# A change to a kernel

A Trainium2 kernel in raw Bass. Each change is traced through the code before it is run; then its result is given, and at the end why.

## The inputs

The reference program's inputs, by name, type and shape:

~~~text
L0_attn_x: float32 [4, 1024, 128]
L0_attn_qkv_w: float32 [384, 128]
L0_attn_qkv_b: float32 [384]
L0_attn_out_w: float32 [128, 128]
L0_attn_out_b: float32 [128]
L0_ffn_ws1: float32 [128, 128]
L0_ffn_bs1: float32 [128]
L0_ffn_ws2: float32 [128, 128]
L0_ffn_bs2: float32 [128]
L0_ffn_We1: float32 [31, 128, 128]
L0_ffn_Be1: float32 [31, 128]
L0_ffn_We2: float32 [31, 128, 128]
L0_ffn_Be2: float32 [31, 128]
L0_ffn_Wr: float32 [128, 31]
L0_ffn_br: float32 [31]
~~~

## The kernel

This version passes the check below. Parts that the changes do not touch are left out, as marked.

~~~python
from contextlib import ExitStack
import concourse.bass as bass
from concourse import mybir
F32 = mybir.dt.float32
BF16 = mybir.dt.bfloat16
I32 = mybir.dt.int32
U32 = mybir.dt.uint32
ALU = mybir.AluOpType
ACT = mybir.ActivationFunctionType
AXX = mybir.AxisListType.X
P = 128
LN_EPS = 1e-5
# ... lines 13 to 15 left out
def macaron_kernel(nc, x_in, qkv_w, qkv_b, out_w, out_b, ws1, bs1, ws2, bs2,
                   we1, be1, we2, be2, wr, br, out):
    BATCH, SEQ, D = x_in.shape
# ... lines 19 to 22 left out
    TILES = BATCH * SEQ // P
    GROUPS = 2
    GT = TILES // GROUPS
    BT = SEQ // P
    QUADS = GT // 4
# ... lines 28 to 47 left out
    with ExitStack() as ctx:
        def sb(name, shape, dt=F32):
            return ctx.enter_context(nc.sbuf_tensor(name, shape, dt))
        def sem(name):
            return ctx.enter_context(nc.semaphore(name))
        bank = [ctx.enter_context(nc.psum_tensor(f"bank{i}", [P, 512], F32)) for i in range(8)]
        experts = sb("experts", [P, E, W_COLS])
        be1_rows = sb("be1_rows", [E, F])
        be2_aug = sb("be2_aug", [P, 4, D])
        wr_sb = sb("wr_sb", [P, E])
        br_all = sb("br_all", [P, E])
        ws1_sb = sb("ws1_sb", [P, F])
        ws2_sb = sb("ws2_sb", [P, D])
        bs1_col = sb("bs1_col", [P, 1])
        attn_wT = sb("attn_wT", [P, 4, D])
        bias_parts = sb("bias_parts", [1, 3, 4 * D], BF16)
        bias3 = sb("bias3", [3, 4 * D], BF16)
        ident = sb("ident", [P, P])
        tri = sb("tri", [P, P])
        before = sb("before", [P, P], BF16)
        ones = sb("ones", [P, P], BF16)
        head_mask = sb("head_mask", [P, HEADS, HA])
        expert_ids = sb("expert_ids", [P, E], BF16)
        row_id = sb("row_id", [P, 1])
        x = sb("x", [P, TILES, D])
        xn = sb("xn", [P, TILES, D])
        xnT = sb("xnT", [P, GT * P])
        sharedT = sb("sharedT", [P, GT * P])
        def norm_buffers(name, n):
            return [sb(f"{name}_stats", [P, n, 6])] + [
                sb(f"{name}_{what}", [P, n], I32 if what == "bits" else F32)
# ... lines 79 to 85 stand in the diff
        logits = sb("logits", [P, GT, RP])
        probs = sb("probs", [P, GT, RP])
        row_max = sb("row_max", [P, GT])
        row_sum = sb("row_sum", [P, GT])
        top = sb("top", [P, GT, 8])
        top_id = sb("top_id", [P, GT, 8], U32)
        top_idf = sb("top_idf", [P, GT, TOPK], BF16)
        one_hot = sb("one_hot", [P, GT, TOPK, E], BF16)
        hot_slots = sb("hot_slots", [P, GT, TOPK, E])
        chosen_a = sb("chosen_a", [P, GT, E], BF16)
        chosen = sb("chosen", [P, GT, E], BF16)
        gates = sb("gates", [P, GT, RP])
        gatesT = sb("gatesT", [P, QUADS, P])
        half_gate = sb("half_gate", [P, TILES, TOPK])
        count_i = sb("count_i", [P, E], I32)
        count_t = sb("count_t", [P, E], I32)
        run_tiles = sb("run_tiles", [P, E])
        run_end = sb("run_end", [P, E])
        run_base = sb("run_base", [P, E])
        zero_row = sb("zero_row", [P, E])
        slot_of = sb("slot_of", [P, GT, E])
        slot_f = sb("slot_f", [P, GT, TOPK])
        slots = sb("slots", [P, TILES, TOPK], U32)
        ended = sb("ended", [P, E])
        tile_expert = sb("tile_expert", [P, 1])
# ... lines 111 to 127 left out
        kv = w_ring[:].rearrange("p r u w -> p (r u w)")[:, 0:2 * HEADS * HA * HD].rearrange(
            "p (b h e d) -> p b h e d", b=2, e=HA, d=HD)
        weighed = hot_slots[:].rearrange("p t k e -> p (t k e)")[:, 0:HEADS * HA * HD].rearrange(
            "p (h e d) -> p h e d", e=HA, d=HD)
        num_den = sb("num_den", [P, HEADS, HA])
        den = sb("den", [P, HEADS])
        den_inv = sb("den_inv", [P, HEADS])
        attn_o = sb("attn_o", [P, D])
        q_oT = sb("q_oT", [P, 2, P])
        state = sb("state", [P, HEADS * HA])
        x_loaded = [sem(f"x_loaded{g}") for g in range(GROUPS)]
        x_early_loaded = sem("x_early_loaded")
        wr_loaded = sem("wr_loaded")
        router_w_loaded = sem("router_w_loaded")
        attn_w_loaded = sem("attn_w_loaded")
        experts_loaded = sem("experts_loaded")
        bias_split = sem("bias_split")
        bias_loaded = sem("bias_loaded")
        zeros_made = sem("zeros_made")
        slots_zeroed = [sem(f"slots_zeroed{g}") for g in range(GROUPS)]
        consts_made = sem("consts_made")
        pool_step = sem("pool_step")
        dve_step = sem("dve_step")
        w_transposed = sem("w_transposed")
        xn_ready = sem("xn_ready")
# ... lines 153 to 159 stand in the diff
        chosen_ready = sem("chosen_ready")
        gates_ready = sem("gates_ready")
        counts_done = sem("counts_done")
        ranks_done = sem("ranks_done")
        slots_ready = sem("slots_ready")
        tile_expert_ready = sem("tile_expert_ready")
        expert_row_done = sem("expert_row_done")
        shared_h_done = sem("shared_h_done")
        sharedT_ready = sem("sharedT_ready")
        gates_transposed = sem("gates_transposed")
        gatesT_ready = sem("gatesT_ready")
        shared_out_done = sem("shared_out_done")
        shared_out_read = sem("shared_out_read")
        router_done = sem("router_done")
        xs_scattered = [sem(f"xs_scattered{g}") for g in range(GROUPS)]
        xs_loaded = [sem(f"xs_loaded{r}") for r in range(RING)]
        xs_transposed = sem("xs_transposed")
        xsT_ready = sem("xsT_ready")
        weights_copied = sem("weights_copied")
        h_done = sem("h_done")
        hT_ready = sem("hT_ready")
        y_done = sem("y_done")
        ys_ready = sem("ys_ready")
        ys_stored = [sem(f"ys_stored{r}") for r in range(RING)]
        y_gathered = [sem(f"y_gathered{r}") for r in range(2)]
# ... lines 185 to 192 left out
        kv_ready = sem("kv_ready")
        kv_ready_pool = sem("kv_ready_pool")
        sums_done = sem("sums_done")
        sums_read = sem("sums_read")
        state_done = sem("state_done")
        state_ready = sem("state_ready")
# ... lines 199 to 212 left out
        def chunk_steps(eng, q, step):
# ... lines 214 to 217 left out
            with eng.Fori(0, loops) as i:
# ... lines 219 to 221 left out
                step(first + c, 0, False, c == CHUNKS - 1)
        def of_chunk(chunks, c, i):
            if isinstance(i, int):
                return chunks[:, c + RING * i, :, :]
            return chunks[:, bass.ds(i * RING + c, 1), :, :].rearrange("p c u d -> p (c u) d")
        def wait_chunks(eng, semaphore, n, i, each=1):
            if isinstance(i, int):
                if n + RING * i > 0:
                    eng.wait_ge(semaphore, each * (n + RING * i))
            else:
                eng.wait_ge(semaphore, i * (RING * each) + each * n)
        def normed_by_act(q, j):
            return j % 2 == 1 or (q >= GROUPS and j < EARLY_QUADS)
        def xn_count(q, j):
            return sum(normed_by_act(p, i) == normed_by_act(q, j)
                       for p in range(q + 1) for i in range(QUADS) if p < q or i <= j)
        def norm_count(q, early=False):
            return sum(1 if p == 1 else 2 for p in range(q + 1)) - (1 if early else 0)
        def xnT_bank(q, j):
            return bank[0 if q >= GROUPS and j <= EARLY_QUADS else j % 2]
        def softmax_parts(q):
            parts = [(0, GT)] if q == 1 else [(0, EARLY), (EARLY, GT)]
            before = sum(1 if p == 1 else 2 for p in range(q))
            return [(a, b, before + i + 1) for i, (a, b) in enumerate(parts)]
# ... lines 246 to 252 stand in the diff
                eng.wait_ge(sums_done, CUTS * (n - 1))
# ... lines 254 to 266 stand in the diff
            def load(dst, src, done):
                sp.dma_start(dst, src).then_inc(done, 16)
            def zero_slots(g):
                sp.dma_start(xs_rows[g].rearrange("(t p) d -> p t d", p=P),
                             zeros.unsqueeze(1).broadcast_to([P, SLOT_TILES, D])).then_inc(slots_zeroed[g], 16)
            load(x[:, 0:EARLY, :], x_tok[:, 0:EARLY, :], x_early_loaded)
            load(wr_sb[:], wr, wr_loaded)
            load(x[:, EARLY:GT, :], x_tok[:, EARLY:GT, :], x_loaded[0])
            load(br_all[:], br.unsqueeze(0).broadcast_to([P, E]), router_w_loaded)
            load(ws1_sb[:], ws1, router_w_loaded)
            load(ws2_sb[:], ws2, router_w_loaded)
            load(bs1_col[:], bs1.unsqueeze(1), router_w_loaded)
            load(be1_rows[:], be1, router_w_loaded)
            load(attn_rows[:, 0:3, :], qkv_w.rearrange("(c p) d -> p c d", p=P), attn_w_loaded)
            load(attn_rows[:, 3, :], out_w, attn_w_loaded)
            load(bias_row[:, 0:3 * D], qkv_b.unsqueeze(0), attn_w_loaded)
            load(bias_row[:, 3 * D:4 * D], out_b.unsqueeze(0), attn_w_loaded)
            sp.wait_ge(zeros_made, 2)
            for j in range(4):
                load(be2_aug[RP * j:RP * j + E, j, :], be2, router_w_loaded)
                load(be2_aug[RP * j + E:RP * j + RP, j, :], bs2.unsqueeze(0), router_w_loaded)
            load(x[:, GT:2 * GT, :], x_tok[:, GT:2 * GT, :], x_loaded[1])
            zero_slots(0)
            load(experts[:, :, 0:F], we1.rearrange("e d f -> d e f"), experts_loaded)
            load(experts[:, :, F:2 * F], we2.rearrange("e f d -> f e d"), experts_loaded)
# ... lines 292 to 315 left out
        def _(pool):
# ... lines 317 to 341 left out
            pool.affine_select(out=head_mask[:], in_=head_mask[:], compare_op=ALU.is_ge, fill=0.0, base=HD - 1,
                               pattern=[[HD, HEADS], [0, HA]], channel_multiplier=-1).then_inc(consts_made, 1)
            def scatter(q, row):
                g, t, k = q % GROUPS, row // TOPK, row % TOPK
                if row == 0:
                    pool.wait_ge(slots_zeroed[g], 16)
                for i, (a, b) in enumerate(SLOT_PARTS):
                    if row == TOPK * a:
                        pool.wait_ge(slots_ready, len(SLOT_PARTS) * q + i + 1)
                n = g * GT + t
                pool.indirect_dma_start(xs_rows[g], bass.IndirectOffsetOnAxis(slots[:, n, k:k + 1], 0),
                                        xn[:, n, :], None).then_inc(xs_scattered[g], 16)
            def gather(q, row):
                g, t, k = q % GROUPS, row // TOPK, row % TOPK
                if row == 0:
                    for r, n in enumerate(stored_before((q + 1) * CHUNKS)):
                        pool.wait_ge(ys_stored[r], 16 * n)
                n = q * QUADS + t // 4
                if row % (4 * TOPK) == 0 and n >= 2:
                    pool.wait_ge(y_gathered[n % 2], 16 * 4 * TOPK * (n // 2))
                pool.indirect_dma_start(y_tok[:, g * GT + t, k, :], None, ys_rows[g],
                                        bass.IndirectOffsetOnAxis(slots[:, g * GT + t, k:k + 1], 0)
                                        ).then_inc(y_gathered[n % 2], 16)
            for move, q in ((scatter, 0), (scatter, 1), (gather, 0)):
                for row in range(GT * TOPK):
# ... lines 367 to 373 stand in the diff
                for row in range(MOVES * GT, GT * TOPK):
                    move(q, row)
            for move, q in ((scatter, GROUPS + 1), (gather, GROUPS), (gather, GROUPS + 1)):
                for row in range(GT * TOPK):
                    move(q, row)
        @block.scalar
        def _(act):
            def copy(dst, src):
                return act.activation(dst, src, ACT.Copy)
            def normed(g, j):
                n = g * QUADS + j
                act.wait_ge(norm_ready, n + 1)
                if n >= 1:
                    act.wait_ge(xa_transposed, n)
                for i in range(4):
                    ins = act.activation(xa[:, i, :], x[:, g * GT + 4 * j + i, :], ACT.Identity,
                                         bias=shift4[:, i:i + 1], scale=rstd4[:, i:i + 1])
                ins.then_inc(xa_ready, 1)
            def turned(g, j):
                n = g * QUADS + j
                act.wait_ge(xa_transposed, n + 1)
                if n == 0:
                    for r in range(RING):
                        act.wait_ge(ys_stored[r], 16 * stored_before(GROUPS * CHUNKS)[r])
                copy(xaT[:, n % 2, :], bank[0][:]).then_inc(xaT_ready, 1)
# ... lines 399 to 410 left out
            def group_rows(q, j, rows):
                for t in [4 * j + i for i in rows]:
                    n = (q % GROUPS) * GT + t
                    ins = act.activation(xn[:, n, :], x[:, n, :], ACT.Identity,
# ... lines 415 to 422 left out
            def route(q):
                g = q % GROUPS
                if q == 0:
                    act.wait_ge(group_norm_ready, norm_count(q, early=True))
                    for j in range(EARLY_QUADS):
                        if normed_by_act(q, j):
                            group_rows(q, j, range(4)).then_inc(xn_ready_act, 1)
# ... lines 430 to 435 left out
                for j in range(early, QUADS):
                    if normed_by_act(q, j):
                        group_rows(q, j, range(4)).then_inc(xn_ready_act, 1)
# ... lines 439 to 487 left out
            def attend(g):
# ... lines 489 to 498 left out
                def early_rows(k):
                    q = GROUPS + g
                    if 0 <= k < 2 * EARLY_QUADS:
# ... lines 502 to 505 left out
                        if k % 2:
                            ins.then_inc(xn_ready_act, 1)
# ... lines 508 to 538 left out
        def _(pe):
            pe.wait_ge(consts_made, 1)
            def quad(g, j):
                n = g * QUADS + j
                pe.wait_ge(xa_ready, n + 1)
                if n >= 1:
                    pe.wait_ge(xaT_ready, n)
                for i in range(4):
                    ins = pe.transpose(bank[0][:, i * P:(i + 1) * P], xa[:, i, :], ident[:])
                ins.then_inc(xa_transposed, 1)
# ... lines 549 to 558 left out
            def turn_group(q, j):
                pe.wait_ge(xn_ready_act if normed_by_act(q, j) else xn_ready, xn_count(q, j))
# ... lines 561 to 566 left out
                for i in range(4):
                    ins = pe.transpose(xnT_bank(q, j)[:, i * P:(i + 1) * P],
                                       xn[:, (q % GROUPS) * GT + 4 * j + i, :], ident[:])
                ins.then_inc(xn_transposed, 1)
            def route(q):
# ... lines 572 to 588 left out
                for j in range(early, QUADS):
                    turn_group(q, j)
                ins = group_logits(4 * early, GT)
                ins.then_inc(logits_done, 1)
                if q == 0:
                    pe.wait_ge(attn_w_loaded, 16 * N_ATTN_W)
                    pe.wait_ge(router_w_loaded, 16 * N_ROUTER_W)
                    pe.transpose(bank[3][:, 0:E], be1_rows[:], ident[0:E, 0:E])
                    for c in range(4):
                        ins = pe.transpose(bank[2][:, c * P:(c + 1) * P], attn_rows[:, c, :], ident[:])
                    ins.then_inc(w_transposed, 1)
                def shared_h(j):
                    if j >= 2:
                        pe.wait_ge(sharedT_ready, q * QUADS + j - 1)
                    pe.matmul(bank[j % 2][:], ws1_sb[:], xnT[:, 512 * j:512 * j + 512],
                              start=True, stop=True).then_inc(shared_h_done, 1)
                def shared_out(j):
                    pe.wait_ge(sharedT_ready, q * QUADS + j + 1)
                    for i in range(4):
                        t = 4 * j + i
                        pe.matmul(bank[2 + j][:, i * P:(i + 1) * P], sharedT[:, t * P:(t + 1) * P], ws2_sb[:],
                                  start=i == 0, stop=False, skip_group_check=True)
                shared_h(0)
                shared_h(1)
                if q == 0:
# ... lines 614 to 627 stand in the diff
                ins.then_inc(counts_done, 1)
                pe.matmul(bank[7][:, 0:GT * E], before[:], chosen[:].rearrange("p t e -> p (t e)"),
                          start=True, stop=False, skip_group_check=True)
                for s in range(1, GT):
# ... lines 632 to 637 stand in the diff
                    pe.wait_ge(xaT_ready, QUADS + 1)
                for j in range(QUADS):
                    ins = pe.transpose(bank[0][:, j * P:(j + 1) * P],
                                       gates[:, 4 * j:4 * j + 4, :].rearrange("p t e -> p (t e)"), ident[:])
                ins.then_inc(gates_transposed, 1)
# ... lines 643 to 651 stand in the diff
                for j in range(QUADS):
                    for i in range(4):
                        ins = pe.matmul(bank[2 + j][:, i * P:(i + 1) * P], gatesT[:, j, :], be2_aug[:, i, :],
# ... lines 655 to 661 stand in the diff
                    wait_chunks(pe, xsT_ready, C - 1, i)
                    for u in range(CH):
                        ins = pe.transpose(bank[C % 2][:, u * P:(u + 1) * P], xs_in[:, r, u, :], ident[:])
                    ins.then_inc(xs_transposed, 1)
                def down(C, i):
                    wait_chunks(pe, hT_ready, C + 1, i)
                    wait_chunks(pe, ys_ready, C - 1, i)
                    for u in range(CH):
                        ins = pe.matmul(bank[4 + C % 2][:, u * P:(u + 1) * P], hT[:, C % 2, u * P:(u + 1) * P],
                                        w_ring[:, C % RING, u, F:2 * F], start=True, stop=True)
                    ins.then_inc(y_done, 1)
                def step(C, i, head, tail):
                    if head:
                        transposes(C, i)
                    if not tail:
                        transposes(C + 1, i)
                    wait_chunks(pe, xsT_ready, C + 1, i)
                    wait_chunks(pe, weights_copied, C + 1, i)
                    wait_chunks(pe, hT_ready, C - 1, i)
                    for u in range(CH):
                        ins = pe.matmul(bank[2 + C % 2][:, u * P:(u + 1) * P], w_ring[:, C % RING, u, 0:F],
                                        xsT[:, C % 2, u * P:(u + 1) * P], start=True, stop=True)
                    ins.then_inc(h_done, 1)
                    if not head:
                        down(C - 1, i)
                    if tail:
                        down(C, i)
                chunk_steps(pe, q, step)
            def attend(g):
                first = g * GT
                burst0 = g * (GT + 1)
# ... lines 693 to 701 stand in the diff
                                  kv[:, n % 2, a:b, :, :].rearrange("p h e d -> p (h e d)"),
                                  start=True, stop=True).then_inc(sums_done, 1)
                    if n >= 1:
                        pe.wait_ge(state_ready, n - n // BT)
                    pe.matmul(bank[5][:, 0:HEADS * HA], qk[:, n % 2, D:2 * D],
                              v_aug[:, n % 2, :, :].rearrange("p h e -> p (h e)"), start=t % BT == 0,
                              stop=True, skip_group_check=True).then_inc(state_done, 1)
                def burst(t):
                    n = burst0 + t
                    if t > 0:
                        pe.wait_ge(attn_o_ready, first + t)
                    if n >= 1:
                        pe.wait_ge(x_attended, first + max(t - 1, 0))
                        pe.wait_ge(q_oT_ready, n)
                    if t < GT:
                        pe.wait_ge(features_ready, first + t + 1)
                        ins = pe.transpose(bank[7][:, 0:P], qk[:, (first + t) % 2, 0:D], ident[:])
                    if t > 0:
                        ins = pe.transpose(bank[7][:, P:2 * P], attn_o[:], ident[:])
                    ins.then_inc(q_o_transposed, 1)
                    if 1 <= t < GT - 2:
                        project(g, t + 2)
                    pe.wait_ge(q_oT_ready, n + 1)
                    if t % BT and t < GT:
                        done = (first + t) - (first + t) // BT
                        pe.wait_ge(state_ready, done)
                        if done > 1:
                            pe.wait_ge(carried_read, done - 1)
                        pe.matmul(bank[6][:, 0:HEADS * HA], q_oT[:, 0, :], state[:], start=True, stop=True
                                  ).then_inc(carried_done, 1)
                    if t > 0:
                        o = bank[7][:, 2 * P:3 * P]
# ... lines 734 to 736 left out
                if g == 0:
                    pe.wait_ge(bias_loaded, 16)
                    quad(0, 0)
# ... lines 740 to 745 left out
                for t in range(GT):
                    if t % 4 == 1 and t + 3 < GT:
                        quad(g, t // 4 + 1)
# ... lines 749 to 766 left out
        def _(dve):
# ... lines 768 to 774 left out
            def norm_stage(k, first, lo, hi, bufs):
# ... lines 776 to 780 left out
                elif k == 1:
                    dve.tensor_tensor(a, s[:, :, 1], s[:, :, 4], ALU.subtract)
                    dve.tensor_tensor(b, s[:, :, 2], s[:, :, 5], ALU.add)
                    ins = dve.tensor_tensor(r, s[:, :, 1], s[:, :, 4], ALU.add)
                elif k == 2:
                    dve.tensor_scalar(m, r, 0.5, None, ALU.mult)
                    dve.tensor_scalar(v, b, 1.0 / D, LN_EPS, ALU.mult, ALU.add)
                    ins = dve.scalar_tensor_tensor(out=f, in0=a, scalar=0.25, in1=a,
                                                   op0=ALU.mult, op1=ALU.mult)
                elif k == 3:
                    ins = dve.tensor_tensor(v, v, f, ALU.add)
# ... lines 792 to 795 left out
                elif k == 6:
                    ins = dve.tensor_scalar(bits, f, -1.0, float(RSQRT_SEED), ALU.mult, ALU.add)
                elif k < 16:
                    y = y0 if k < 10 else r
                    if (k - 7) % 3 == 0:
                        ins = dve.tensor_tensor(a, y, y, ALU.mult)
                    elif (k - 7) % 3 == 1:
                        ins = dve.scalar_tensor_tensor(out=b, in0=a, scalar=-0.5, in1=v, op0=ALU.mult, op1=ALU.mult)
                    else:
                        ins = dve.scalar_tensor_tensor(out=r, in0=b, scalar=1.5, in1=y, op0=ALU.add, op1=ALU.mult)
                else:
                    ins = dve.scalar_tensor_tensor(out=sh, in0=m, scalar=-1.0, in1=r,
                                                   op0=ALU.mult, op1=ALU.mult)
# ... lines 809 to 819 left out
            def group_rows(q, a, b):
                first = (q % GROUPS) * GT
                for j in range(a, b):
                    if normed_by_act(q, j):
                        continue
                    for t in range(4 * j, 4 * j + 4):
                        ins = dve.tensor_scalar(xn[:, first + t, :], x[:, first + t, :], group_norm[1][:, t:t + 1],
                                                group_norm[3][:, t:t + 1], ALU.subtract, ALU.mult)
                    ins.then_inc(xn_ready, 1)
            def group_stats(q):
# ... lines 830 to 838 left out
                elif q == 1:
                    dve.wait_ge(x_loaded[1], 16)
                    dve.wait_ge(xn_ready_act, xn_count(0, QUADS - 1))
# ... lines 842 to 859 left out
            def softmax(q, lo, hi, n):
# ... lines 861 to 867 left out
                link(dve.tensor_tensor(lg, raw, br_all[:].unsqueeze(1).broadcast_to([P, hi - lo, E]), ALU.add))
                link(dve.tensor_reduce(row_max[:, lo:hi], lg, AXX, ALU.max))
                dve.tensor_tensor(lg, lg, per_tile(row_max[:, lo:hi]), ALU.subtract).then_inc(exp_asked, 1)
                if q == 0 and hi == GT:
                    dve.wait_ge(w_transposed, 1)
                    dve.tensor_copy(experts[:, :, 2 * F], bank[3][:, 0:E]).then_inc(consts_made, 1)
                dve.wait_ge(exp_done, n)
                link(dve.tensor_reduce(row_sum[:, lo:hi], pr, AXX, ALU.add))
                link(dve.reciprocal(row_sum[:, lo:hi], row_sum[:, lo:hi]))
                link(dve.tensor_tensor(pr, pr, per_tile(row_sum[:, lo:hi]), ALU.mult))
                for t in range(lo, hi):
                    ins = dve.max(top[:, t, :], probs[:, t, 0:E])
                link(ins)
                for t in range(lo, hi):
                    ins = dve.max_index(top_id[:, t, :], top[:, t, :], probs[:, t, 0:E])
                first = (q % GROUPS) * GT
                link(dve.tensor_scalar(half_gate[:, first + lo:first + hi, :], top[:, lo:hi, 0:TOPK], 0.5, None,
                                       ALU.mult))
                link(dve.tensor_copy(top_idf[:, lo:hi, :], top_id[:, lo:hi, 0:TOPK]))
                link(dve.tensor_tensor(one_hot[:, lo:hi, :, :],
                                       top_idf[:, lo:hi, :].unsqueeze(3).broadcast_to([P, hi - lo, TOPK, E]),
                                       expert_ids[:].unsqueeze(1).unsqueeze(1).broadcast_to([P, hi - lo, TOPK, E]),
                                       ALU.is_equal))
            def route(q):
                g = q % GROUPS
                first = g * GT
                def link(ins):
                    link_filled(q, ins)
                group_stats(q)
# ... lines 897 to 909 stand in the diff
                    dve.wait_ge(router_w_loaded, 16 * N_ROUTER_W)
                for part in softmax_parts(q):
                    softmax(q, *part)
                link(dve.tensor_tensor(chosen_a[:], one_hot[:, :, 0, :], one_hot[:, :, 1, :], ALU.add))
                dve.tensor_tensor(chosen[:], chosen_a[:], one_hot[:, :, 2, :], ALU.add).then_inc(chosen_ready, 1)
                dve.wait_ge(chosen_ready, q + 1)
                dve.tensor_tensor(gates[:, :, 0:E], probs[:, :, 0:E], chosen[:], ALU.mult).then_inc(gates_ready, 1)
                dve.wait_ge(counts_done, q + 1)
                link(dve.tensor_scalar(count_i[:], bank[6][:, 0:E], float(P - 1), None, ALU.add))
                link(dve.tensor_scalar(count_t[:], count_i[:], 7, None, ALU.logical_shift_right))
                link(dve.tensor_copy(run_tiles[:], count_t[:]))
                link(dve.tensor_tensor_scan(run_end[:], run_tiles[:], zero_row[:], 0.0, ALU.add, ALU.add))
                dve.tensor_scalar(ended[:], run_end[:], row_id[:, 0:1], None, ALU.is_le)
                link(dve.tensor_tensor(run_base[:], run_end[:], run_tiles[:], ALU.subtract))
                link(dve.tensor_reduce(tile_expert[:], ended[:], AXX, ALU.add))
                dve.tensor_scalar(tile_expert[:], tile_expert[:], float(E - 1), None, ALU.min
                                  ).then_inc(tile_expert_ready, 1)
                link(dve.tensor_scalar(run_base[:], run_base[:], float(P), None, ALU.mult))
                dve.wait_ge(ranks_done, q + 1)
                for a, b in SLOT_PARTS:
                    link(dve.tensor_tensor(slot_of[:, a:b, :],
                                           bank[7][:, a * E:b * E].rearrange("p (t e) -> p t e", e=E),
                                           run_base[:].unsqueeze(1).broadcast_to([P, b - a, E]), ALU.add))
                    link(dve.tensor_tensor(hot_slots[:, a:b, :, :], one_hot[:, a:b, :, :],
                                           slot_of[:, a:b, :].unsqueeze(2).broadcast_to([P, b - a, TOPK, E]),
# ... lines 935 to 941 stand in the diff
                    dve.wait_ge(shared_out_done, q * QUADS + j + 1)
                    xq = x[:, first + 4 * j:first + 4 * j + 4, :].rearrange("p t d -> p (t d)")
# ... lines 944 to 950 stand in the diff
                    ins = dve.tensor_copy(bias_parts[:, k, :], bias_row[:])
                    if k < 2:
                        link(ins)
                        link(dve.tensor_copy(bias_part[:], bias_parts[:, k, :]))
                        link(dve.tensor_tensor(bias_row[:], bias_row[:], bias_part[:], ALU.subtract))
                ins.then_inc(bias_split, 1)
            def run_experts(q):
                g = q % GROUPS
                def expert_ids_of(c, n, i):
                    at = g * P + c * CH
                    at = slice(at, at + n * CH) if isinstance(i, int) else bass.ds(i * (RING * CH) + at, n * CH)
                    _, ids = nc.values_load_multi_w_load_instructions(
                        expert_tab[0:1, at], engines=(mybir.EngineType.DVE,), min_val=0, max_val=E - 1,
                        skip_runtime_bounds_check_because="the table's values are capped at E - 1")
                    return {c + k: ids[k * CH:(k + 1) * CH] for k in range(n)}
                def weights(C, i):
                    wait_chunks(dve, y_done, C - RING + 1, i)
                    for u, e in enumerate(ids[C - q * CHUNKS]):
                        ins = dve.tensor_copy(w_ring[:, C % RING, u:u + 1, :], experts[:, bass.ds(e, 1), :])
                    ins.then_inc(weights_copied, 1)
                def turned(C, i):
                    wait_chunks(dve, xs_transposed, C + 1, i)
                    wait_chunks(dve, h_done, C - 1, i)
                    dve.tensor_copy(xsT[:, C % 2, :], bank[C % 2][:, 0:CH * P]).then_inc(xsT_ready, 1)
                ids = {}
# ... lines 976 to 999 left out
            def add_choice(q, j, k, tiles=range(4)):
# ... lines 1001 to 1004 left out
                for t in [first + i for i in tiles]:
                    ins = dve.scalar_tensor_tensor(out=x[:, t, :], in0=y_tok[:, t, k, :],
                                                   scalar=half_gate[:, t, k:k + 1], in1=x[:, t, :],
                                                   op0=ALU.mult, op1=ALU.add)
# ... lines 1009 to 1028 left out
                    dve.tensor_copy(rstd4[:], quad_norm[3][:])
                    dve.tensor_copy(shift4[:], quad_norm[8][:]).then_inc(norm_ready, 1)
            def attend(g):
                first = g * GT
                BEFORE_OUTER = 13
                early_step = [0]
                def early_stage(t, k):
                    if k == 0 and t >= STATS_LAG:
                        dve.wait_ge(x_attended, first + t - STATS_LAG + 1)
                        landed = mark(norm_stage(0, first, t - STATS_LAG, t - STATS_LAG + 1, group_norm))
                        if t - STATS_LAG < EARLY:
                            early_step[0] = landed
                    stage = 1 + 8 * (t - EARLY - STATS_LAG) + 2 * (k - 1)
                    if k > 0 and 0 < stage < NORM_STAGES:
                        for i in range(stage, stage + 2):
                            dve.wait_ge(dve_step, early_step[0])
                            if i == NORM_STAGES - 1:
                                dve.wait_ge(xn_ready_act, xn_count(GROUPS + g - 1, QUADS - 1))
                            ins = norm_stage(i, first, 0, EARLY, group_norm)
                            if i == NORM_STAGES - 1:
                                ins.then_inc(group_norm_ready, 1)
                            else:
                                early_step[0] = mark(ins)
                def gap(t, k):
                    early_stage(t, k)
# ... lines 1054 to 1061 stand in the diff
                        j = (t + 3) // 4 + 1
                        if j < QUADS:
                            quad_stage(g, j, 5 * ((t + 3) % 4) + k)
                    elif g == 0 and t >= GT - 4:
                        quad_stage(1, 0, 5 * (t - GT + 4) + k)
                def apply(t):
                    n = first + t
                    qh = qk[:, n % 2, 0:D].rearrange("p (h d) -> p h d", h=HEADS)
                    for c, (a, b) in enumerate(HEAD_CUTS):
                        s = bank[2 + c][:, 0:(b - a) * HA * HD].rearrange("p (h e d) -> p h e d", e=HA, d=HD)
                        dve.wait_ge(sums_done, CUTS * n + c + 1)
                        dve.tensor_tensor(weighed[:, a:b, :, :], s,
                                          qh[:, a:b, :].unsqueeze(2).broadcast_to([P, b - a, HA, HD]), ALU.mult
                                          ).then_inc(sums_read, 1)
                    gap(t, 1)
                    dve.wait_ge(sums_read, CUTS * (n + 1))
                    summed = mark(dve.tensor_reduce(num_den[:], weighed[:], AXX, ALU.add))
                    gap(t, 2)
                    dve.wait_ge(dve_step, summed)
                    if t % BT:
                        dve.wait_ge(carried_done, n - n // BT)
                        nd = num_den[:].rearrange("p h e -> p (h e)")
                        ins = dve.tensor_tensor(nd, nd, bank[6][:, 0:HEADS * HA], ALU.add)
                        ins.then_inc(carried_read, 1)
                        gap(t, 3)
                        dve.wait_ge(carried_read, n - n // BT)
                    else:
                        gap(t, 3)
                    guarded = mark(dve.tensor_scalar(den[:], num_den[:, :, HD], DEN_EPS, None, ALU.max))
                    gap(t, 4)
                    dve.wait_ge(dve_step, guarded)
                    inverted = mark(dve.reciprocal(den_inv[:], den[:]))
                    if t % BT != BT - 1:
                        dve.wait_ge(state_done, n + 1)
                        dve.tensor_tensor(state[:], bank[5][:, 0:HEADS * HA],
                                          head_mask[:].rearrange("p h e -> p (h e)"), ALU.mult
                                          ).then_inc(state_ready, 1)
                    dve.wait_ge(dve_step, inverted)
                    if n >= 1:
                        dve.wait_ge(q_o_transposed, g * (GT + 1) + t + min(t, 1))
                    dve.tensor_tensor(attn_o[:].rearrange("p (h e) -> p h e", h=HEADS), num_den[:, :, 0:HD],
                                      den_inv[:].unsqueeze(2).broadcast_to([P, HEADS, HD]), ALU.mult
# ... lines 1104 to 1112 stand in the diff
                if layer == 0:
                    route(0)
                    route(1)
                    split_biases()
                run_experts(2 * layer)
                run_experts(2 * layer + 1)
                for g in range(GROUPS):
                    if layer == 0:
                        attend(g)
                        route(GROUPS + g)
                    else:
                        for j in range(QUADS):
                            for k in range(TOPK - 1):
                                link(add_choice(GROUPS + g, j, k))
                            add_choice(GROUPS + g, j, TOPK - 1).then_inc(x_final, 1)
_INS = ['L0_attn_x', 'L0_attn_qkv_w', 'L0_attn_qkv_b', 'L0_attn_out_w', 'L0_attn_out_b',
        'L0_ffn_ws1', 'L0_ffn_bs1', 'L0_ffn_ws2', 'L0_ffn_bs2', 'L0_ffn_We1', 'L0_ffn_Be1',
        'L0_ffn_We2', 'L0_ffn_Be2', 'L0_ffn_Wr', 'L0_ffn_br']
def kernel(**inputs):
    import numpy as _np
    import concourse.bacc as _bacc
    from concourse import mybir as _mybir
    from concourse.bass_utils import run_bass_kernel_spmd as _run
    nc = _bacc.Bacc("TRN2", target_bir_lowering=False, num_devices=1)
    arrays, args = {}, []
# ... lines 1138 to 1146 left out
~~~

## The check

Each version is built for the chip and then run in the instruction-level simulator with its race detector on. The run must end, and the outputs must be finite and agree with the reference within bounds. A version can fail by a data race, a semaphore race, a deadlock, NaN or inf, wrong values, a read of memory that it has not written, or a refusal by the build. The simulator fills memory that was never written with NaN and refuses most reads of bytes that still belong to an earlier tile.

## Change 1, to the kernel above

~~~diff
--- before.py
+++ after.py
@@ -79,7 +79,6 @@
                 for what in ("mean", "var", "rstd", "a", "b", "bits", "bits_value", "shift")]
         group_norm = norm_buffers("group", GT)
         quad_norm = norm_buffers("quad", 4)
-        scratch_col = sb("scratch_col", [P, 1])
         exp_table = sb("exp_table", [P, 1])
         rstd4 = sb("rstd4", [P, 4])
         shift4 = sb("shift4", [P, 4])
@@ -153,7 +152,6 @@
         xn_ready_act = sem("xn_ready_act")
         xn_transposed = sem("xn_transposed")
         xnT_ready = sem("xnT_ready")
-        residual_ready = sem("residual_ready")
         logits_done = sem("logits_done")
         exp_asked = sem("exp_asked")
         exp_done = sem("exp_done")
@@ -246,7 +244,7 @@
         def logits_bank(q, t):
             return bank[7 if q != 1 and t >= EARLY else 6]
         MOVES = 2
-        DVE_OUTERS = 1
+        OUTERS_BY_DVE = [0]
         def outer(eng, n):
             eng.wait_ge(features_ready, n + 1)
             if n >= 2:
@@ -254,13 +252,13 @@
             k = qk[:, n % 2, D:2 * D].rearrange("p (h d) -> p h d", h=HEADS)
             eng.tensor_tensor(kv[:, n % 2, :, :, :], k.unsqueeze(2).broadcast_to([P, HEADS, HA, HD]),
                               v_aug[:, n % 2, :, :].unsqueeze(3).broadcast_to([P, HEADS, HA, HD]), ALU.mult
-                              ).then_inc(kv_ready if n % GT < DVE_OUTERS else kv_ready_pool, 1)
+                              ).then_inc(kv_ready if n in OUTERS_BY_DVE else kv_ready_pool, 1)
         def wait_outer(eng, n):
-            g, t = n // GT, n % GT
-            if t < DVE_OUTERS:
-                eng.wait_ge(kv_ready, g * DVE_OUTERS + t + 1)
+            by_dve = sum(m <= n for m in OUTERS_BY_DVE)
+            if n in OUTERS_BY_DVE:
+                eng.wait_ge(kv_ready, by_dve)
             else:
-                eng.wait_ge(kv_ready_pool, g * (GT - DVE_OUTERS) + t - DVE_OUTERS + 1)
+                eng.wait_ge(kv_ready_pool, n + 1 - by_dve)
         block = ctx.enter_context(nc.Block())
         @block.sync
         def _(sp):
@@ -367,7 +365,7 @@
                     move(q, row)
             for g, move, q in ((0, gather, 1), (1, scatter, GROUPS)):
                 for t in range(GT):
-                    if t >= DVE_OUTERS:
+                    if g * GT + t not in OUTERS_BY_DVE:
                         outer(pool, g * GT + t)
                     for row in range(MOVES * t, MOVES * t + MOVES):
                         move(q, row)
@@ -614,14 +612,10 @@
                     pe.wait_ge(consts_made, 3)
                 else:
                     pe.wait_ge(shared_out_read, q * QUADS)
-                for j in range(QUADS - 2):
+                before_ranks = 1 if q >= GROUPS else 2
+                for j in range(before_ranks):
                     shared_h(j + 2)
                     shared_out(j)
-                if q > 0:
-                    shared_out(QUADS - 2)
-                    shared_out(QUADS - 1)
-                if q == GROUPS:
-                    quad(1, 0)
                 pe.wait_ge(chosen_ready, q + 1)
                 for t in range(GT):
                     ins = pe.matmul(bank[6][:, 0:E], ones[:], chosen[:, t, :], start=t == 0, stop=t == GT - 1)
@@ -632,6 +626,12 @@
                     ins = pe.matmul(bank[7][:, s * E:GT * E], ones[:], chosen[:, 0:GT - s, :].rearrange("p t e -> p (t e)"),
                               start=False, stop=s == GT - 1, skip_group_check=True)
                 ins.then_inc(ranks_done, 1)
+                for j in range(before_ranks, QUADS):
+                    if j + 2 < QUADS:
+                        shared_h(j + 2)
+                    shared_out(j)
+                if q == GROUPS:
+                    quad(1, 0)
                 pe.wait_ge(gates_ready, q + 1)
                 pe.wait_ge(sharedT_ready, (q + 1) * QUADS)
                 if q == GROUPS:
@@ -643,9 +643,6 @@
                 pe.wait_ge(tile_expert_ready, q + 1)
                 pe.matmul(bank[6][0:1, P:2 * P], tile_expert[:], ident[:], start=True, stop=True
                           ).then_inc(expert_row_done, 1)
-                if q == 0:
-                    shared_out(QUADS - 2)
-                    shared_out(QUADS - 1)
                 if q == GROUPS:
                     project(1, 0)
                 pe.wait_ge(gatesT_ready, q + 1)
@@ -655,7 +652,7 @@
                                         start=False, stop=True, skip_group_check=True)
                     ins.then_inc(shared_out_done, 1)
             def run_experts(q):
-                pe.wait_ge(router_done, 2 * (q // 2 + 1))
+                pe.wait_ge(shared_out_read, QUADS * GROUPS * (q // GROUPS + 1))
                 def transposes(C, i):
                     r = C % RING
                     pe.wait_ge(xs_loaded[r], 16 * (C // RING + 1) + (i * 16 if not isinstance(i, int) else 0))
@@ -693,9 +690,9 @@
                 def running_sums(t):
                     n = first + t
                     wait_outer(pe, n)
-                    if t == 0:
-                        pe.wait_ge(shared_out_read, QUADS * (GROUPS + g))
                     for c, (a, b) in enumerate(HEAD_CUTS):
+                        if t == 0:
+                            pe.wait_ge(shared_out_read, QUADS * (GROUPS + g - 1) + c + 1)
                         if n >= 1:
                             pe.wait_ge(sums_read, CUTS * (n - 1) + c + 1)
                         pe.matmul(bank[2 + c][:, 0:(b - a) * HA * HD], tri[:],
@@ -897,13 +894,6 @@
                 if q >= GROUPS:
                     dve.wait_ge(xs_scattered[g], 16 * GT * TOPK * (q // GROUPS))
                 group_rows(q, 0 if q == 1 else EARLY_QUADS, QUADS)
-                def add_normed():
-                    dve.wait_ge(xn_ready, xn_count(q, QUADS - 2))
-                    dve.wait_ge(xn_ready_act, xn_count(q, QUADS - 1))
-                    xg = x[:, first:first + GT, :]
-                    dve.scalar_tensor_tensor(out=xg, in0=xn[:, first:first + GT, :], scalar=0.5, in1=xg,
-                                             op0=ALU.mult, op1=ALU.add).then_inc(residual_ready, 1)
-                    dve.wait_ge(residual_ready, q + 1)
                 fill(q)
                 fill(q)
                 if q == 0:
@@ -935,7 +925,6 @@
                                            ALU.mult))
                     link(dve.tensor_reduce(slot_f[:, a:b, :], hot_slots[:, a:b, :, :], AXX, ALU.add))
                     dve.tensor_copy(slots[:, first + a:first + b, :], slot_f[:, a:b, :]).then_inc(slots_ready, 1)
-                add_normed()
                 dve.wait_ge(expert_row_done, q + 1)
                 link(dve.tensor_copy(expert_tab[0:1, g * P:g * P + P], bank[6][0:1, P:2 * P]))
                 for j in range(QUADS):
@@ -944,7 +933,11 @@
                     dve.scalar_tensor_tensor(out=xq, in0=bank[2 + j][:], scalar=0.5, in1=xq,
                                              op0=ALU.mult, op1=ALU.add).then_inc(shared_out_read, 1)
                 dve.wait_ge(shared_out_read, QUADS * (q + 1))
-                dve.tensor_copy(scratch_col[:], row_max[:, 0:1]).then_inc(router_done, 1)
+                dve.wait_ge(xn_ready, xn_count(q, QUADS - 2))
+                dve.wait_ge(xn_ready_act, xn_count(q, QUADS - 1))
+                xg = x[:, first:first + GT, :]
+                dve.scalar_tensor_tensor(out=xg, in0=xn[:, first:first + GT, :], scalar=0.5, in1=xg,
+                                         op0=ALU.mult, op1=ALU.add).then_inc(router_done, 1)
                 dve.wait_ge(router_done, q + 1)
             def split_biases():
                 for k in range(3):
@@ -1054,8 +1047,8 @@
                     if t == 0 and k == 0 and g == 0:
                         for i in range(QUAD_STAGES):
                             quad_stage(g, 1, i)
-                            if i == BEFORE_OUTER and DVE_OUTERS:
-                                outer(dve, first)
+                            if i == BEFORE_OUTER and 0 in OUTERS_BY_DVE:
+                                outer(dve, 0)
                     elif t == 0 and k == 4 and g == 1:
                         quad_stage(g, 1, QUADS_AHEAD)
                     elif 0 < t <= GT - 8:
@@ -1104,9 +1097,7 @@
                                       ).then_inc(attn_o_ready, 1)
                 for t in range(GT):
                     gap(t, 0)
-                    if t == 0 and g == 1 and DVE_OUTERS:
-                        outer(dve, first)
-                    if t + 1 < DVE_OUTERS:
+                    if first + t + 1 in OUTERS_BY_DVE:
                         outer(dve, first + t + 1)
                     apply(t)
             for layer in range(2):
~~~

### Trace

1. Hunks in order.
 - `scratch_col` and `residual_ready` are deleted.
 - `DVE_OUTERS = 1` becomes `OUTERS_BY_DVE = [0]`. `outer` and `wait_outer` select `kv_ready` or `kv_ready_pool` by tile number.
 - The Pool loop issues every outer product except tile 0, so tile GT moves to Pool.
 - PE `route`: `before_ranks` (1 or 2) replaces the split of `shared_h`/`shared_out` (banks 0 to 5). The rest, and `quad(1, 0)` (bank 0), move after the rank matmuls.
 - The q == 0 `shared_out` pair moves ahead of the gates transpose.
 - PE `run_experts` waits `shared_out_read` instead of `router_done`.
 - `running_sums` at t == 0 waits per cut on `QUADS * (GROUPS + g - 1) + c + 1`, formerly `QUADS * (GROUPS + g)` once.
 - DVE: `add_normed` leaves the place before the shared adds and becomes the last step, incrementing `router_done`.
 - DVE `attend`: the g == 1 first outer product is removed.

2. Constants. Banks are `bank[2 + j]` for j < QUADS, while bank 6 holds counts and the expert row, so QUADS is at most 4. For q = 0, `shared_h(j + 2)` runs with j = 0, 1 and reads `xnT[:, 512 * 3:...]` of width GT*P, so QUADS is at least 4. Hence QUADS = 4 and GT = 16. Cuts use banks 2+c, and bank 5 holds the state beside them. A shared_out group therefore occupies banks 2, 3, 4 and 5.

3. Outer counts. n = 0: `by_dve` = 1, PE waits `kv_ready` 1, and DVE issues `outer(dve, 0)` at t = 0, k = 0, g = 0. n = 1: PE waits `kv_ready_pool` 1. n = 16: it waits 16, and Pool has issued tiles 1 to 16. n = 31: it waits 31, and Pool issued 31 in all. In `attend`, `first + t + 1 in OUTERS_BY_DVE` is never true. The counts agree.

4. Does Pool's tile 16 overwrite kv early? It writes `kv[:, 0]`, last read by the sums of tile 14. `eng.wait_ge(sums_done, CUTS * (n - 1))` demands the sums of tiles 0 to 14. That closes it.

5. Can Pool deadlock, now that scatter(2) stands behind `outer(pool, 16)`? The outer product needs features of tile 16, from `project(1, 0)`, which PE issues in route(2) after `tile_expert_ready` and before `gatesT_ready`. In the printed lines route(2) waits only for `xs_scattered[g]` at 16 * GT * TOPK * 1, which scatter(0) provides. No cycle appears.

6. PE route order. For q = 2: shared_h(0), (1), then j = 0 gives shared_h(2), shared_out(0); then counts and ranks; then j = 1 gives shared_h(3), shared_out(1), followed by shared_out(2), (3). shared_h(2) waits `sharedT_ready` q*4+1, so bank 0 was read; shared_h(3) waits q*4+2, so bank 1 was. `quad(1, 0)` writes bank 0 after shared_out(3), which waits `sharedT_ready` q*4+4. For q = 0, consts_made 3 guards bank 3 as before. Counts use bank 6 and ranks bank 7, apart from the moved work.

7. Moved residual. The shared adds now write x without first waiting on `xn_ready_act`. Could ACT still be reading x for xn? `shared_out_done` follows matmuls after `pe.wait_ge(sharedT_ready, (q + 1) * QUADS)`, and sharedT comes from xnT, whose transposes wait `xn_ready_act` or `xn_ready` in `turn_group`. So all xn rows are written before DVE touches x. The final add waits `shared_out_read` QUADS*(q+1), ordering it after the four adds, then both xn semaphores. `router_done` is waited on at the end. All operands are SBUF except one PSUM input per add, which is legal.

8. `run_experts` on PE, q = 0 and 1: waits `shared_out_read` 8, every read of banks 2 to 5 in routes 0 and 1. DVE read `bank[6]`'s expert row before those adds. For q = 2, 3 the wait is 16. This replacement covers the banks.

9. `running_sums(0)`, g = 0: waits are 4+1, 4+2, ... ; PE already waited for 8 at `run_experts`, so these are met.

10. `running_sums(0)`, g = 1: n = 16. The waits are `QUADS * (2 + 1 - 1) + c + 1` = 9, 10, 11, up to the number of cuts. How many cuts are there? One cut must fit 512 fp32 columns of `(b - a) * HA * HD`, and the heads span D = 128 with `num_den[:, :, HD]` as the extra column, so HA = HD + 1. HD = 8 gives 72 per head, 7 heads at most, 16 heads, hence 3 cuts, banks 2 to 4; HD = 16 would need 8 cuts, more than the banks allow. In any layout bank 5 is not a cut bank, since sums and state are both live. The last wait is thus at most 8+3 = 11.

11. After the cuts PE issues `pe.matmul(bank[5][:, 0:HEADS * HA], ...)` for the state. Bank 5 is also `bank[2 + 3]`, the fourth shared_out quad of route(2). DVE reads it with `in0=bank[2 + j][:]`, j = 3, and that read's completion takes `shared_out_read` from 11 to 12. The former wait was `QUADS * (GROUPS + g)` = 12. Is anything else holding the state matmul? `pe.wait_ge(state_ready, n - n // BT)` counts updates of tiles 0 to 15, finished in attend(0) before DVE began route(2).

12. Other candidates. Formerly `wait_outer(16)` waited on DVE's own outer product, which stood after route(2) in DVE order; it is now Pool's, depending on features and old sums. `sums_read` CUTS*15+c+1 belongs to tile 15. If `burst(0)` goes first, it waits `x_attended` 16 (group 0), `q_oT_ready` and `features_ready`; none is incremented by a printed DVE line after the j = 3 read. The first DVE signal after it that PE could need, `attn_o_ready` for tile 16, itself requires `sums_done`. The preamble of attend(1) and the call site of `running_sums` are left out.

13. So DVE's read of bank 5 and PE's `start=True` write of it have no ordering line between them. The Trainium skill's PSUM page requires guarding by bank and quadrant, since a TensorE write beside a VectorE read of one bank collides and is not arbitrated. PE can be as near as one DVE add (after 11 comes the j = 3 add of 512 fp32 from PSUM), while the cut-2 matmul is shorter.

14. Weighing. Steps 3 to 9 close. The remaining fault is bank 5 in step 11: the per-cut wait accounts for banks 2 to 4 and leaves the state bank out. Its first meeting would be in attend(1), as an unordered PSUM access. Wrong values could follow on a bad schedule, but the race detector should report first. Only left-out lines, such as the preamble, could supply an order.

Verdict before the run: it fails with a data race (chance of passing: 12 in 100).

### Result

The version failed with a data race.

~~~text
PsumBankConflict: PSUM bank conflict (core 0): PE WRITE(bank5) and the earlier DVE READ(bank5) both use PSUM bank 5, partitions 0-31, and nothing orders them: the earlier instruction is DVE instruction #968 and engine PE is only synchronized with DVE instructions through #967.
Prior Instruction I-7632 : DVE TensorScalarPtr wait:S[shared_out_done]>=12 out=[dt.float32@x_set+1536:[[4096, 128], [1, 512]]] in=[dt.float32@bank5_set:[[512, 128], [1, 512]], 0.5, dt.float32@x_set+1536:[[4096, 128], [1, 512]]] op0=AluOpType.mult reverse0=False op1=AluOpType.add reverse1=False apply_transpose=False is_tensor_scalar_addr=False is_scalar_tensor_tensor=True is_tensor_tensor_scan=False negate_second_output=False  update:S[shared_out_read]++1
Current Instruction I-4353 :  PE Matmult wait:S[state_ready]>=14 out=[dt.float32@bank5_set:[[512, 128], [1, 144]]] in=[dt.float32@v_aug_set:[[288, 128], [1, 144]], dt.float32@qk_set+128:[[512, 128], [1, 128]]] start_tensor_calc=True stop_tensor_calc=True tile_size=(128, 128) tile_position=(0, 0)  update:S[state_done]++1
~~~

## Trying a fix

Step 11 of the trace found this fault. `PE WRITE(bank5)` is its state matmul, with `S[state_ready]>=14` for n = 16; the DVE read, waiting `S[shared_out_done]>=12`, is its j = 3 add. The last cut wait, 11, synchronizes PE through #967; the unordered read is #968.

~~~diff
--- before.py
+++ after.py
@@ -699,4 +699,6 @@
                                   kv[:, n % 2, a:b, :, :].rearrange("p h e d -> p (h e d)"),
                                   start=True, stop=True).then_inc(sums_done, 1)
+                    if t == 0:
+                        pe.wait_ge(shared_out_read, QUADS * (GROUPS + g))
                     if n >= 1:
                         pe.wait_ge(state_ready, n - n // BT)
~~~

For g = 1 the state matmul now waits for `shared_out_read` 12, which the j = 3 add of route(2) itself raises; for g = 0 it waits for 8, already met. Those adds need nothing from attend(1), so no deadlock should follow, and the cuts keep their own waits. The added increments of route(3) come later. The remaining risk is a second conflict hidden by this one, on left-out lines, such as readers of x beside the moved residual. Chance of passing: 86 in 100.

The patched version passed the check.

The pass confirms that the wait for 12 before the bank 5 write cures the race; the patched version was not run on a chip. The cuts keep their earlier waits, so only the overlap of tile 16's state matmul, and of PE work queued behind it, with the j = 3 add is given up. For g = 0 the wait is already met. The simulator showed no second conflict; no moved hunk was tested alone.

## Why change 1 failed

The deciding rule, from the Trainium skill's PSUM page, is that accesses of two engines to one bank and quadrant must be ordered. Before the change PE waited for `QUADS * (GROUPS + g)` ahead of the first cut. Tile 16's outer product was also DVE's, issued after route(2) and awaited through `kv_ready` 2. The change removed both. A chip would be harmed when they overlap: a collision error and wrong data in the read (not run).

The trace in hindsight. The verdict before the run was right, by the true cause. Steps 10 and 11 decided it.

Step 12 is false in "The first DVE signal after it that PE could need, `attn_o_ready` for tile 16": `sums_read` for tile 16 comes earlier in `apply`, and PE needs it for tile 17 (49 for its first cut). It too requires tile 16's `sums_done`, and the printed PE lines wait on it only after tile 16's bank 5 write, so the conclusion stands.

Steps 12 and 14 left the unseen preamble of `attend(1)` open; the result shows it supplies no order. The patched version's pass supports steps 3 to 9 in the simulator.

To carry over. When one wait covering several PSUM banks is split into per-bank waits, list every bank the following matmuls write, and check that the one outside the loop still waits for its last reader. Check also whether moving an instruction to another engine removed an order that its semaphore had supplied.
